# A change to a kernel

A Trainium2 kernel in raw Bass. Each change is traced through the code before it is run; then its result is given, and at the end why.

## The inputs

From the reference program:

~~~python
kernel_name = 'mk_seq_postln_d1_jaxref_r8_3449e5'
~~~

The reference program's inputs, by name, type and shape:

~~~text
L0_attn_x: float32 [2, 1024, 256]
L0_attn_Wq: float32 [256, 256]
L0_attn_Wk: float32 [256, 64]
L0_attn_Wv: float32 [256, 64]
L0_attn_Wo: float32 [256, 256]
L0_ffn_router_w: float32 [8, 256]
L0_ffn_gate_up_proj: float32 [8, 256, 1024]
L0_ffn_down_proj: float32 [8, 512, 256]
L0_ffn_shared_gate_w: float32 [256, 512]
L0_ffn_shared_up_w: float32 [256, 512]
L0_ffn_shared_down_w: float32 [512, 256]
~~~

## The kernel

This version passes the check below. Parts that the changes do not touch are left out, as marked.

~~~python
import concourse.bass as bass
from concourse import mybir
from contextlib import ExitStack
F32 = mybir.dt.float32
BF16 = mybir.dt.bfloat16
I32 = mybir.dt.int32
ALU = mybir.AluOpType
ACT = mybir.ActivationFunctionType
AX = mybir.AxisListType
P = 128
B, T, C = 2, 1024, 256
NTOK = B * T
NH, NG, D = 16, 4, 16
HG = NH // NG
NU = B * NG
E, H, I = 8, 256, 512
KC = C // P
NT = NTOK // P
CH = 512
NCH = NTOK // CH
TPC = CH // P
FC = I // P
NQ = T // P
M_ROWS, AL_ROWS = 3, 4
ROW0 = M_ROWS + AL_ROWS
Q_PART = (0, 0, 0, 1, 1, 2)
K_PART = (0, 1, 2, 0, 1, 0)
K_RUNS = ((0, 3), (3, 2), (5, 1))
TH0 = ROW0 + D * len(Q_PART)
SUBS = 32
TH = NQ * (P // SUBS - 1)
KROWS = TH0 + TH
assert KROWS <= P
SCALE = float(D) ** -0.5
EPS = 1e-5
MT = NTOK // P + E - 1
NZ = 4
VW = D + 1
VP = 32
STEP = 3
LOOPS = (NU - 2) // STEP
assert LOOPS * STEP == NU - 2
CF_ID, CF_SEL, CF_IOTA, CF_LE, CF_THR = 0, 128, 256, 264, 328
CF_J = CF_THR + NT
CF_TOK = CF_J + MT
CF_N = CF_TOK + NT
CB_ID, CB_MQK, CB_TRI, CB_ONE = 0, 128, 256, 384
CB_N = 512
def row_max_tiles():
    tiles = []
    for qi in range(NQ):
        w = min(qi + 1, 4) * P
        heads = [[0, 1, 2, 3]] if qi == 0 else [[0, 1], [2], [3]] if qi == 1 else [[h] for h in range(HG)]
        tiles += [(qi, hs[0], len(hs), 0, w, False) for hs in heads]
        if qi >= 4:
            w = (qi - 3) * P
            per = max(1, 4 * P // w) if w != 3 * P else 1
            tiles += [(qi, h, per, 4 * P, w, True) for h in range(0, HG, per)]
    return tiles
def prob_group(s):
    tiles = []
    for j in range(4):
        if s <= j:
            tiles.append((j, 0, j, s, s == 0, s == j))
        else:
            qi, i, at = NQ - 1 - j, s - j - 1, NQ - 2 - 2 * j
            kb = i if i < at else qi if i == at else i - 1
            tiles.append((j, 1, qi, kb, i == 0, s == GROUPS - 1))
    return sorted(tiles, key=lambda tile: tile[2] != tile[3])
def first_tiles(n):
    lots, i = len(JOBS) - FIRST_A, n - FIRST_A
    return range(i * (NA - 1) // lots, (i + 1) * (NA - 1) // lots)
JOBS = [(c, k) for c in (0, 1) for k in (0, 2)] + [(0, 1), (1, 1)] + [(c, k) for c in (2, 3) for k in (0, 2)] + [
    (2, 1), (3, 1)]
NJ = len(JOBS)
UNIT0_JOBS = 4
NP = 4
assert UNIT0_JOBS == NP and NJ % NP == 0
FIRST_A = 6
UNIT1_AT, LATE_AT, ACT_CASTS = 8, 9, 6
A_TILES = row_max_tiles()
NA = len(A_TILES) + 1
GROUPS = 9
SB = 3
LEAD, AHEAD = 2, 14
LONG, SHORT = "SMSMSMWMSM", "SMSMSMWMS"
ORDER = (SHORT, LONG) * 4 + (SHORT,)
assert NA % 2 == 0 and GROUPS % STEP == 0 and sum(o.count("M") for o in ORDER) == NA
def max_index(u, t, last=False):
    if t == NA - 1:
        return u * NA + NA - 1 if last else (u + 1) * NA + LEAD - 1
    if isinstance(u, int) and u == 0:
        return t
    return u * NA + (t - 1 if t < LEAD else t)
def max_stream(u):
    own = [(u, t) for t in range(NA - 1)]
    if u == 0:
        return own
    return own[:LEAD] + [(u - 1, NA - 1)] + own[LEAD:] + ([(u, NA - 1)] if u == NU - 1 else [])
def layer(nc, x_d, xT_d, wq_d, wk_d, wv_d, wo_d, rt_d, gu_d, dn_d, sg_d, su_d, sd_d, cf_d, cb_d, al_d, one_d, zero_d, thq_d, thk_d,
          out_d):
    with ExitStack() as ctx:
        def sb(name, shape, dt=F32):
            return ctx.enter_context(nc.sbuf_tensor(name, shape, dt))
        def sem(name):
            return ctx.enter_context(nc.semaphore(name))
        qparts_d = nc.dram_tensor("qparts", [3, NU * HG * D, T], BF16, kind="Internal").ap()
        kparts_d = nc.dram_tensor("kparts", [3, NU * D, T], BF16, kind="Internal").ap()
        yT_d = nc.dram_tensor("yT", [2, 4, VP, B * NH, P], F32, kind="Internal").ap()
        rden_d = nc.dram_tensor("rden", [B, 2, 4, NH, P], F32, kind="Internal").ap()
        xs_d = nc.dram_tensor("xs", [MT * P, C + 1], F32, kind="Internal").ap()
        acc_d = nc.dram_tensor("acc", [NTOK + NZ, C], F32, kind="Internal").ap()
        ps = ctx.enter_context(nc.psum_tensor("ps", [P, 8, 512], F32))
        wgu = sb("wgu", [P, E * KC * 2 * I])
        qk_or_dn = sb("qk_or_dn", [P, E * FC * H])
        qk16 = qk_or_dn[:, :].bitcast(BF16)
        Q6 = [qk16[:, i * HG * T:(i + 1) * HG * T].rearrange("p (h t) -> p h t", h=HG) for i in range(STEP)]
        k_at = STEP * HG * T
        K6 = [qk16[:, k_at + i * T:k_at + (i + 1) * T] for i in range(STEP)]
        wdn = qk_or_dn
        wsg = sb("wsg", [P, KC, I])
# ... lines 122 to 125 left out
        pr2 = probs[:, :, :].rearrange("p a b -> p (a b)")
        xTc = pr2[:, 0:NCH * KC * CH].rearrange("p (c k t) -> p c k t", c=NCH, k=KC)
        x1T = pr2[:, 0:KC * NTOK].rearrange("p (k t) -> p k t", k=KC)
        rows = sb("rows", [P, NT, C + 1])
        V_all = sb("V_all", [P, NU, NQ, VW])
        Vs = sb("Vs", [P, STEP, NQ, VP])
        yU = sb("yU", [P, 2, 512])
        wq = yU[:, 0, :].rearrange("p (k n) -> p k n", k=KC)
        wkv = yU[:, 1, 0:KC * P].rearrange("p (k n) -> p k n", k=KC)
        wo = sb("wo", [P, KC, C])
        rt = sb("rt", [P, KC, E])
        cf = sb("cf", [P, CF_N])
        cb = sb("cb", [P, CB_N], BF16)
        tmp = sb("tmp", [P, 4096 + 2 * (C + 1)])
        t16 = tmp[:, 0:NP * 3 * CH // 2].bitcast(BF16)
        parts0 = [t16[:, r * 3 * CH:(r + 1) * 3 * CH].rearrange("p (a t) -> p a t", a=3) for r in range(NP)]
        rest0 = [tmp[:, 3072 + r * CH:3072 + (r + 1) * CH] for r in range(2)]
        vT = tmp[NG * D:P, 4096:4096 + CH]
        yTc = [tmp[:, i * 1024:(i + 1) * 1024].rearrange("p (k t) -> p k t", k=KC) for i in range(3)]
        rdc = [tmp[0:NH, 3072 + i * CH:3072 + (i + 1) * CH] for i in range(2)]
        den = tmp[:, 4096:4096 + 256]
        hT = tmp[:, 0:2048].rearrange("p (f t) -> p f t", f=FC)
        hT0 = tmp[:, 3072:3584]
        sG = [tmp[:, 2048 + i * 512:2048 + (i + 1) * 512] for i in range(2)]
        esG = [tmp[:, i * 512:(i + 1) * 512] for i in range(2)]
        eh = [tmp[:, 1024 + i * 512:1024 + (i + 1) * 512] for i in range(2)]
        ehT = [tmp[:, 2048 + i * 512:2048 + (i + 1) * 512].rearrange("p (f t) -> p f t", f=FC) for i in range(2)]
        xs = [tmp[:, 4096 + i * (C + 1):4096 + (i + 1) * (C + 1)] for i in range(2)]
        xsT = [tmp[:, 3584 + i * 256:3584 + (i + 1) * 256].rearrange("p (k t) -> p k t", k=KC) for i in range(2)]
        z = [rows[:, i, 0:C] for i in range(NZ)]
        mx0 = sb("mx0", [P, HG, NQ])
        mx1 = sb("mx1", [P, HG, 4])
        mrest = sb("mrest", [P, HG * NQ])
        mparts = sb("mparts", [P, 3, HG * NQ], BF16)
        mrow = sb("mrow", [3 * HG * NQ, P], BF16)
        credit = sb("credit", [1, 8])
        bst = sb("bst", [P, NT, 6])
# ... lines 163 to 180 left out
        after = sb("after", [P, MT, E])
# ... lines 182 to 189 left out
        def hidden_part(c, f):
            return hT0 if f == 0 and c % 2 else hT[:, f, :]
        id16 = cb[:, CB_ID:CB_ID + P]
        mask_qk = cb[:, CB_MQK:CB_MQK + P]
        tri = cb[:, CB_TRI:CB_TRI + P]
        ones = cb[:, CB_ONE:CB_ONE + P]
        s_wq, s_w0, s_x, s_wo, s_wsh, s_wgu, s_wdn = (
            sem(n) for n in ("s_wq", "s_w0", "s_x", "s_wo", "s_wsh", "s_wgu", "s_wdn"))
        s_xT = [sem(f"s_xT{i}") for i in range(NCH)]
        s_prj, s_ph, s_pr, s_pm, s_pl, s_vT, s_vps, s_vev = (
            sem(n) for n in ("s_prj", "s_ph", "s_pr", "s_pm", "s_pl", "s_vT", "s_vps", "s_vev"))
        s_pw = [sem(f"s_pw{i}") for i in range(NP)]
        s_one, s_seen = [sem(f"s_one{i}") for i in range(STEP)], sem("s_seen")
        s_qk = [sem(f"s_qk{i}") for i in range(STEP)]
        s_vinit, s_vs = sem("s_vinit"), sem("s_vs")
        s_aps, s_amax, s_split, s_mparts, s_mrow = (
            sem(n) for n in ("s_aps", "s_amax", "s_split", "s_mparts", "s_mrow"))
        s_st, s_exp, s_mask, s_pv, s_yev = (sem(n) for n in ("s_st", "s_exp", "s_mask", "s_pv", "s_yev"))
        s_yst = [sem(f"s_yst{i}") for i in range(2)]
        s_den, s_rd, s_rds = sem("s_den"), sem("s_rd"), sem("s_rds")
        s_ch = [sem(f"s_ch{i}") for i in range(NCH)]
        s_rb, s_yn, s_op, s_res, s_bn, s_rstd, s_x1, s_tp, s_x1T, s_lg = (
            sem(n) for n in ("s_rb", "s_yn", "s_op", "s_res", "s_bn", "s_rstd", "s_x1", "s_tp", "s_x1T", "s_lg"))
        s_half = sem("s_half")
        s_zero, s_zf = sem("s_zero"), sem("s_zf")
        s_rt, s_oh, s_rank, s_ez, s_score, s_slot, s_xsc = (
            sem(n) for n in ("s_rt", "s_oh", "s_rank", "s_ez", "s_score", "s_slot", "s_xsc"))
        s_sc = sem("s_sc")
        s_g, s_u, s_sg, s_h, s_dn, s_acc = (sem(n) for n in ("s_g", "s_u", "s_sg", "s_h", "s_dn", "s_acc"))
        s_xs = [sem(f"s_xs{i}") for i in range(2)]
        s_et, s_ete, s_eg, s_eu, s_es, s_eh, s_eht, s_ehe, s_ed = (
            sem(n) for n in ("s_et", "s_ete", "s_eg", "s_eu", "s_es", "s_eh", "s_eht", "s_ehe", "s_ed"))
        s_accd, s_tok = (sem(n) for n in ("s_accd", "s_tok"))
        s_zin = [sem(f"s_zin{i}") for i in range(NZ)]
        s_z, s_zst, s_zmv, s_zrs, s_fin = (sem(n) for n in ("s_z", "s_zst", "s_zmv", "s_zrs", "s_fin"))
        s_out = [sem(f"s_out{i}") for i in range(NZ)]
        S_QK = 16 * (2 + len(Q_PART) + len(K_RUNS))
        def a_bank(u, t):
            if u == 0 and t < NA - 1:
                return t % 3
            return (0, 1, 7)[max_index(u, t, u == NU - 1) % 3]
        block = ctx.enter_context(nc.Block())
        @block.sync
        def _(sp):
            def wait_for(sem, value):
                sp.wait_ge(sem, value)
                sp.sem_inc(s_seen, 1)
            def load_unit(u, i):
                load_unit_head(u, i)
                load_unit_q(u, i)
                load_unit_k(u, i)
            def load_unit_head(u, i):
                sp.dma_start(Q6[i][0:M_ROWS, :, :].rearrange("p h t -> p (h t)"), zero_d).then_inc(s_qk[i], 16)
                sp.dma_start(K6[i][M_ROWS:ROW0, :], al_d[bass.ds(u * AL_ROWS, AL_ROWS), :]).then_inc(s_qk[i], 16)
            def load_unit_q(u, i):
                for s, part in enumerate(Q_PART):
                    r = ROW0 + s * D
                    sp.dma_start(Q6[i][r:r + D, :, :], qparts_d[part, bass.ds(u * HG * D, HG * D), :]
                                 .rearrange("(h d) t -> d h t", h=HG)).then_inc(s_qk[i], 16)
            def load_unit_k(u, i):
                for s, n in K_RUNS:
                    r = ROW0 + s * D
                    sp.dma_start(K6[i][r:r + n * D, :], kparts_d[0:n, bass.ds(u * D, D), :]).then_inc(s_qk[i], 16)
            def store_y(u, bank):
                wait_for(s_yev, u * 2 + (bank + 1 + 2))
                sp.dma_start(yT_d[bank].rearrange("j d h t -> (j d) h t")[:, bass.ds(u * HG, HG), :],
                             yU[:, bank, :].rearrange("p (h t) -> p h t", h=HG)).then_inc(s_yst[bank], 16)
            def max_rows(u, i, last=False):
                sp.wait_ge(s_amax, max_index(u, NA - 1, last) + 1)
                n = HG * NQ
                for p in range(3):
                    sp.dma_start(Q6[i][p:p + 1, :, :].rearrange("o h t -> o (h t)")
                                 .rearrange("o (a b) -> o a b", a=n),
                                 mrow[p * n:(p + 1) * n, :]).then_inc(s_mrow, 16)
            def load_den(b):
                sp.dma_start(den[:, b * P:(b + 1) * P],
                             yT_d[:, :, D, b * NH:(b + 1) * NH, :].rearrange("a j h t -> (a j) h t")
                             ).then_inc(s_den, 16)
            def store_rden(b):
                sp.wait_ge(s_rd, b + 1)
                sp.dma_start(rden_d[b].rearrange("a j h t -> (a j h) t"),
                             den[:, b * P:(b + 1) * P]).then_inc(s_rds, 16)
                sp.wait_ge(s_rds, 16 * (b + 1))
            def load_yT(c):
                b, n = c // 2, D // KC
                for kc in range(KC):
                    for j in range(TPC):
                        sp.dma_start(yTc[c % 3][:, kc, j * P:(j + 1) * P],
                                     yT_d[c % 2, j, kc * n:(kc + 1) * n, b * NH:(b + 1) * NH, :]
                                     ).then_inc(s_ch[c], 16)
            def load_rden(c):
                sp.dma_start(rdc[c % 2].rearrange("h (j t) -> h j t", j=TPC),
                             rden_d[c // 2, c % 2].rearrange("j h t -> h j t")).then_inc(s_ch[c], 16)
            def step(u, k, last=False, more=True):
                if more:
                    sp.wait_ge(s_pv, u * GROUPS + 3)
                    load_unit(u + 2, (k + 2) % STEP)
                store_y(u, 0)
                if not last:
                    max_rows(u + 1, (k + 1) % STEP, isinstance(u, int) and u == NU - 2)
                store_y(u, 1)
            def load_rows(i):
                sp.dma_start(Q6[i][M_ROWS:ROW0, :, :].rearrange("p h t -> p (h t)"), one_d).then_inc(s_one[i], 16)
                sp.dma_start(K6[i][0:M_ROWS, :], one_d[0:M_ROWS, 0:T]).then_inc(s_one[i], 16)
                sp.dma_start(Q6[i][TH0:KROWS, :, :].rearrange("p h t -> p (h t)"), thq_d).then_inc(s_one[i], 16)
                sp.dma_start(K6[i][TH0:KROWS, :], thk_d).then_inc(s_one[i], 16)
            def load_x(c):
                sp.dma_start(xTc[:, c], xT_d[:, c * CH:(c + 1) * CH].rearrange("(k p) t -> p k t", p=P)
                             ).then_inc(s_xT[c], 16)
            load_x(0)
            sp.dma_start(wq, wq_d.rearrange("(k p) n -> p k n", p=P)).then_inc(s_wq, 16)
            sp.dma_start(wkv[:, :, 0:NG * D], wk_d.rearrange("(k p) n -> p k n", p=P)).then_inc(s_w0, 16)
            sp.dma_start(wkv[:, :, NG * D:P], wv_d.rearrange("(k p) n -> p k n", p=P)).then_inc(s_w0, 16)
            load_x(1)
            sp.dma_start(cf[:], cf_d).then_inc(s_w0, 16)
            sp.dma_start(cb[:], cb_d).then_inc(s_w0, 16)
            load_x(2)
            load_x(3)
            load_rows(0)
            load_unit_head(0, 0)
            for n in range(NJ):
                sp.wait_ge(s_pl, n + 1)
                c, k = JOBS[n]
                b, col = c // 2, (c % 2) * CH
                if k < 2:
                    r, m, dst = b * NH * D + k * P, P, qparts_d
                else:
                    r, m, dst = b * NG * D, NG * D, kparts_d
                sp.dma_start(dst[:, r:r + m, col:col + CH].rearrange("a r t -> r a t"),
                             parts0[n % NP][0:m, :, :]).then_inc(s_pw[n % NP], 16)
                if n == UNIT0_JOBS - 1:
                    for i in range(NP):
                        sp.wait_ge(s_pw[i], 16)
                    load_unit_k(0, 0)
                    load_unit_q(0, 0)
                    load_rows(1)
                    load_unit_head(1, 1)
                if n == UNIT1_AT:
                    load_unit_k(1, 1)
                if n == UNIT1_AT + 1:
                    load_unit_q(1, 1)
                    load_rows(2)
            for i in range(NP):
                sp.wait_ge(s_pw[i], 16 * NJ // NP)
            max_rows(0, 0)
            with sp.Fori(0, LOOPS, 1) as it:
                for k in range(STEP):
                    step(it * STEP + k, k)
            for u in range(LOOPS * STEP, NU):
                step(u, u % STEP, last=(u == NU - 1), more=False)
                if u == NU - 2:
                    load_den(0)
                    store_rden(0)
                    for c in range(2):
# ... lines 344 to 359 left out
            def load_tile(j, k):
                sp.dma_start(xs[k], xs_d[bass.ds(j * P, P), :]).then_inc(s_xs[k], 16)
            acc_t = acc_d[0:NTOK, :].rearrange("(n p) c -> p n c", p=P)
            for c in range(NCH):
                v = slice(c * TPC, (c + 1) * TPC)
                if c == NCH - 1:
                    sp.wait_ge(s_sc, 16 * NT)
# ... lines 367 to 376 left out
                sp.wait_ge(s_out[i], 16 * ((MT + NZ - 1 - i) // NZ))
        @block.tensor
        def _(pe):
            pe.wait_ge(s_wq, 16)
            def job(n):
                c, k = JOBS[n]
                pe.wait_ge(s_xT[c], 16)
                if n >= 4:
                    pe.wait_ge(s_pr, n - 3)
                    if JOBS[n - 4][1] == 2:
                        pe.wait_ge(s_vT, JOBS[n - 4][0] + 1)
                for kc in range(KC):
                    w = wq[:, kc, k * P:(k + 1) * P] if k < 2 else wkv[:, kc, :]
                    mm = pe.matmul(ps[:, 4 + n % 4, :], w, xTc[:, c, kc, :], start=kc == 0, stop=kc == KC - 1)
                mm.then_inc(s_prj, 1)
            def values(c):
                pe.wait_ge(s_vT, c + 1)
                if c >= 1:
                    pe.wait_ge(s_vev, c)
                for t in range(TPC):
                    mm = pe.transpose(ps[:, 3, t * NG * D:(t + 1) * NG * D], vT[:, t * P:(t + 1) * P],
                                      cf[NG * D:P, CF_ID + NG * D:CF_ID + P])
                mm.then_inc(s_vps, 1)
            def max_tile(u, k, t):
                bank = a_bank(u, t)
                i = max_index(u, t, u == NU - 1)
                if i >= 3:
                    pe.wait_ge(s_amax, i - 2)
                if t == NA - 1:
                    pe.wait_ge(s_mparts, u + 1)
                    pe.transpose(ps[0:3 * HG * NQ, bank, 0:P // 2].bitcast(BF16),
                                 mparts[:, :, :].rearrange("p a b -> p (a b)"), id16).then_inc(s_aps, 1)
                    return
                qi, h0, nh, k0, w, _ = A_TILES[t]
                diag = qi * P - k0
                for i in range(nh):
                    q = Q6[k][0:KROWS, h0 + i, qi * P:(qi + 1) * P]
                    o = ps[:, bank, i * w:(i + 1) * w]
                    masked = diag < w
                    mm = pe.matmul(o, q, K6[k][0:KROWS, k0:k0 + w], start=True, stop=not masked)
                    if masked:
                        mm = pe.matmul(o[:, diag:diag + P], id16, mask_qk, start=False, stop=True)
                mm.then_inc(s_aps, 1)
            def score(u, s, p):
                k, i = u % STEP, u * (4 * GROUPS) + 4 * s + p
                _, _, qi, kb, _, _ = prob_group(s)[p]
                if s == 0 and p == 0:
                    pe.wait_ge(s_mrow, u * 48 + 48)
                    pe.wait_ge(s_vs, u + 1)
                pe.wait_ge(s_exp, i + 1)
                o = ps[:, 4 + i % SB, :]
                pe.matmul(o, K6[k][0:KROWS, kb * P:(kb + 1) * P], Q6[k][0:KROWS, :, qi * P:(qi + 1) * P],
                          start=True, stop=True).then_inc(s_st, 1)
            def weigh(u, s):
                pe.wait_ge(s_exp, u * (4 * GROUPS) + 4 * s + 4 + SB)
                if s <= 1:
                    pe.wait_ge(s_yev, u * 2 + s + 1)
                if s < GROUPS - 1:
                    pe.wait_ge(s_mask, u * (GROUPS - 1) + s + 1)
                for p, (j, bank, _, kb, begins, ends) in enumerate(prob_group(s)):
                    mm = pe.matmul(ps[32 * j:32 * j + VP, 2 + bank, :], Vs[:, u % STEP, kb, :],
                                   probs[:, 4 * (s % 3) + p, :], start=begins, stop=ends, skip_group_check=True)
                mm.then_inc(s_pv, 1)
            def some(todo, n):
                for v, t in todo[:n]:
                    if t == 0:
                        if v < STEP:
                            pe.wait_ge(s_one[v], 64)
                        pe.wait_ge(s_qk[v % STEP], S_QK * (v // STEP + 1))
                    max_tile(v, v % STEP, t)
                del todo[:n]
            def step(u):
                todo = max_stream(u + 1)[AHEAD:] if u + 1 < NU else []
                if u + 2 < NU:
                    todo += max_stream(u + 2)[:AHEAD]
                for s in range(1, GROUPS + 1):
                    at = 0
                    for c in ORDER[s - 1]:
                        if c == "M":
                            some(todo, 1)
                        elif c == "W":
                            weigh(u, s - 1)
                        elif s < GROUPS or u + 1 < NU:
                            score(u + s // GROUPS, s % GROUPS, at)
                            at += 1
                assert not todo
            for n in range(NJ):
                if n == 1:
                    pe.wait_ge(s_w0, 16 * 4)
                job(n)
                if n and JOBS[n - 1][1] == 2:
                    values(JOBS[n - 1][0])
                if n == FIRST_A + 1:
                    pe.wait_ge(s_one[0], 64)
                    pe.wait_ge(s_qk[0], S_QK)
                if n > FIRST_A:
                    for t in first_tiles(n - 1):
                        max_tile(0, 0, t)
            for t in first_tiles(NJ - 1):
                max_tile(0, 0, t)
            some(max_stream(1)[:AHEAD], AHEAD)
            for p in range(4):
                score(0, 0, p)
            for u in range(NU):
                step(u)
            def spread(c):
                pe.wait_ge(s_ch[c], 16 * (KC * TPC + 1))
                if c >= 2:
                    pe.wait_ge(s_yn, c - 1)
                pe.matmul(ps[:, c % 2, :], sel, rdc[c % 2], start=True, stop=True).then_inc(s_rb, 1)
            def project(c):
                pe.wait_ge(s_yn, c + 1)
                for t in range(TPC):
                    n = c * TPC + t
                    at = TPC - 1 - t if c % 2 else t
                    if n >= 2:
                        pe.wait_ge(s_res, n - 1)
# ... lines 494 to 513 left out
            def gate_up(n):
                c, f = n // FC, n % FC
                if n >= 2:
                    pe.wait_ge(s_h, n - 1)
                for w, bank, done in ((wsg, 0, s_g), (wsu, 1, s_u)):
                    for kc in range(KC):
                        mm = pe.matmul(ps[:, bank + 2 * (n % 2), :], w[:, kc, f * P:(f + 1) * P],
                                       x1T[:, kc, c * CH:(c + 1) * CH], start=kc == 0, stop=kc == KC - 1)
                    mm.then_inc(done, 1)
            def down(c):
                pe.wait_ge(s_h, FC * (c + 1))
                for t in range(TPC):
                    n = c * TPC + t
                    if n >= 2:
                        pe.wait_ge(s_acc, n - 1)
                    for f in range(FC):
                        mm = pe.matmul(ps[:, 4 + n % 2, 0:H], hidden_part(c, f)[:, t * P:(t + 1) * P], wsd[:, f, :],
                                       start=f == 0, stop=f == FC - 1)
                    mm.then_inc(s_dn, 1)
            def rows_T(j):
                k = j % 2
                pe.wait_ge(s_xs[k], (j // 2 + 1) * 16)
                if j >= 1:
                    pe.wait_ge(s_ete, j)
                for kc in range(KC):
                    mm = pe.transpose(ps[:, 6, kc * P:(kc + 1) * P], xs[k][:, kc * P:(kc + 1) * P], idf)
                mm.then_inc(s_et, 1)
# ... lines 541 to 593 left out
            def hidden_T(j):
                k = j % 2
                pe.wait_ge(s_eh, j + 1)
                if j >= 2:
                    pe.wait_ge(s_ehe, j - 1)
                for f in range(FC):
                    mm = pe.transpose(ps[:, 4 + k, f * P:(f + 1) * P], eh[k][:, f * P:(f + 1) * P], idf)
                mm.then_inc(s_eht, 1)
            def expert_down(j):
                pe.wait_ge(s_ehe, j + 1)
                if j >= 1:
                    pe.wait_ge(s_z, j)
                for f in range(FC):
                    mm = pe.matmul(ps[:, 7, 0:H], ehT[j % 2][:, f, :],
                                   wdn[:, bass.ds(experts[j] * (FC * H) + f * H, H)],
                                   start=f == 0, stop=f == FC - 1)
                mm.then_inc(s_ed, 1)
# ... lines 611 to 622 left out
        def _(act):
            def put_values(c):
                act.wait_ge(s_vps, c + 1)
                b = c // 2
                for t in range(TPC):
                    kb = (c % 2) * TPC + t
                    ins = act.activation(V_all[:, b * NG:(b + 1) * NG, kb, 0:D],
                                         ps[:, 3, t * NG * D:(t + 1) * NG * D].rearrange("p (g d) -> p g d", g=NG),
                                         ACT.Copy)
                ins.then_inc(s_vev, 1)
            later_loads = [(x_all[:], x_d, s_x), (wo[:], wo_d, s_wo), (rt[:], rt_d, s_wo), (wsg[:], sg_d, s_wsh),
                           (wsu[:], su_d, s_wsh), (wsd[:], sd_d, s_wsh)]
            def cast_rest(n):
                m = P if JOBS[n][1] < 2 else NG * D
                act.wait_ge(s_pr, n + 1)
                act.activation(parts0[n % NP][0:m, 1, :], rest0[n % 2][0:m, :], ACT.Copy).then_inc(s_pm, 1)
            for n in range(NJ):
                c, k = JOBS[n]
                m = P if k < 2 else NG * D
                act.wait_ge(s_prj, n + 1)
                if n >= NP:
                    act.wait_ge(s_pw[n % NP], 16 * (n // NP))
                act.activation(parts0[n % NP][0:m, 0, :], ps[0:m, 4 + n % 4, :], ACT.Copy).then_inc(s_ph, 1)
                i = 2 * (n - LATE_AT)
                for dst, src, done in later_loads[i:i + 2] if i >= 0 else []:
                    act.dma_start(dst, src.rearrange("(k p) n -> p k n", p=P)).then_inc(done, 16)
                if k == 2:
                    if c >= 1:
                        act.wait_ge(s_vps, c)
                    act.activation(vT, ps[NG * D:P, 4 + n % 4, :], ACT.Copy).then_inc(s_vT, 1)
                if n and JOBS[n - 1][1] == 2:
                    put_values(JOBS[n - 1][0])
                if n >= ACT_CASTS:
                    cast_rest(n)
            def weights(u, s):
                for p in range(4):
                    act.wait_ge(s_st, u * (4 * GROUPS) + 4 * s + p + 1)
                    if p == 0:
                        act.wait_ge(s_pv, u * GROUPS + s + 1)
                    act.activation(probs[:, 4 * (s % 3) + p, :], ps[:, 4 + (4 * s + p) % SB, :], ACT.Exp, scale=SCALE
                                   ).then_inc(s_exp, 1)
            def step(u, last=False):
                for s in range(1, GROUPS):
                    weights(u, s)
                    if s == 4:
                        act.wait_ge(s_pv, u * GROUPS + 4 + 3)
                        act.wait_ge(s_yst[0], u * 16 + 16)
                        act.activation(yU[:, 0, :], ps[:, 2, :], ACT.Copy).then_inc(s_yev, 1)
                if not last:
                    weights(u + 1, 0)
                act.wait_ge(s_pv, u * GROUPS + GROUPS + 3)
                act.wait_ge(s_yst[1], u * 16 + 16)
                act.activation(yU[:, 1, :], ps[:, 3, :], ACT.Copy).then_inc(s_yev, 1)
            weights(0, 0)
            with act.Fori(0, LOOPS, 1) as it:
                for k in range(STEP):
                    step(it * STEP + k)
            for u in range(LOOPS * STEP, NU):
                step(u, last=u == NU - 1)
            for c in range(NCH):
                for kc in range(KC):
                    act.wait_ge(s_tp, KC * c + kc + 1)
                    act.activation(x1T[:, kc, c * CH:(c + 1) * CH], ps[:, 4 + kc, :], ACT.Copy).then_inc(s_x1T, 1)
            act.wait_ge(s_rt, 2)
            act.activation(score[:], top[:], ACT.Exp, scale=-1.0).then_inc(s_ez, 1)
# ... lines 688 to 692 left out
            def rows_T(j):
                k = j % 2
                act.wait_ge(s_et, j + 1)
                if j >= 2:
                    act.wait_ge(s_eu, j - 1)
                act.activation(xsT[k].rearrange("p k t -> p (k t)"), ps[:, 6, 0:C], ACT.Copy).then_inc(s_ete, 1)
                act.activation(tok[:, j:j + 1], xs[k][:, C:C + 1], ACT.Copy).then_inc(s_tok, 1)
            def silu(j):
                k = j % 2
                act.wait_ge(s_eg, j + 1)
                if j >= 2:
                    act.wait_ge(s_eh, j - 1)
                act.activation(esG[k], ps[:, 2 * k, :], ACT.Silu).then_inc(s_es, 1)
            def hidden_T(j):
                k = j % 2
                act.wait_ge(s_eht, j + 1)
                if j >= 2:
                    act.wait_ge(s_ed, j - 1)
                act.activation(ehT[k].rearrange("p f t -> p (f t)"), ps[:, 4 + k, :], ACT.Copy).then_inc(s_ehe, 1)
            rows_T(0)
            rows_T(1)
# ... lines 714 to 721 left out
        def _(dve):
            def reduce_tile(u, t):
                qi, h0, nh, k0, w, second = A_TILES[t]
                dve.wait_ge(s_aps, max_index(u, t) + 1)
                o = mx1[:, h0:h0 + nh, qi - 4] if second else mx0[:, h0:h0 + nh, qi]
                dve.tensor_reduce(o, ps[:, a_bank(u, t), 0:nh * w].rearrange("p (h w) -> p h w", h=nh), AX.X,
                                  ALU.max).then_inc(s_amax, 1)
            for n in range(NJ):
                m = P if JOBS[n][1] < 2 else NG * D
                h, md, rest = parts0[n % NP][0:m, 0, :], parts0[n % NP][0:m, 1, :], rest0[n % 2][0:m, :]
                dve.wait_ge(s_ph, n + 1)
                if n >= 2:
                    dve.wait_ge(s_pl, n - 1)
                dve.tensor_tensor(rest, ps[0:m, 4 + n % 4, :], h, ALU.subtract).then_inc(s_pr, 1)
                if n < ACT_CASTS:
                    dve.wait_ge(s_pr, n + 1)
                    dve.tensor_copy(md, rest).then_inc(s_pm, 1)
                if n >= FIRST_A:
                    for t in first_tiles(n):
                        reduce_tile(0, t)
            dve.wait_ge(s_vev, NCH)
            dve.memset(credit[:, 0:1], 0.0).then_inc(s_exp, SB)
            dve.memset(credit[:, 1:2], 0.0).then_inc(s_pv, 3)
            dve.memset(credit[:, 2:3], 0.0).then_inc(s_yev, 2)
            dve.memset(credit[:, 3:4], 0.0).then_inc(s_yst[0], 16)
            dve.memset(credit[:, 4:5], 0.0).then_inc(s_yst[1], 16)
            def split_max(u):
                dve.wait_ge(s_amax, max_index(u, NA - 2) + 1)
                dve.tensor_tensor(mx0[:, :, 4:NQ], mx0[:, :, 4:NQ], mx1[:], ALU.max).then_inc(s_split, 1)
                dve.wait_ge(s_split, u * 4 + 1)
                m = mx0[:, :, :].rearrange("p h q -> p (h q)")
                dve.tensor_scalar(mparts[:, 0, :], m, -1.0, None, ALU.mult).then_inc(s_split, 1)
                dve.wait_ge(s_split, u * 4 + 2)
                dve.scalar_tensor_tensor(mrest[:], m, -1.0, mparts[:, 0, :], ALU.mult, ALU.subtract
                                         ).then_inc(s_split, 1)
                dve.wait_ge(s_split, u * 4 + 3)
                dve.tensor_copy(mparts[:, 1, :], mrest[:]).then_inc(s_split, 1)
                dve.wait_ge(s_split, u * 4 + 4)
                dve.tensor_tensor(mparts[:, 2, :], mrest[:], mparts[:, 1, :], ALU.subtract).then_inc(s_mparts, 1)
            def turned_max(u):
                dve.wait_ge(s_aps, max_index(u, NA - 1, u == NU - 1) + 1)
                if u > 0:
                    dve.wait_ge(s_mrow, u * 48)
                dve.tensor_copy(mrow[:], ps[0:3 * HG * NQ, a_bank(u, NA - 1), 0:P // 2].bitcast(BF16)
                                ).then_inc(s_amax, 1)
            split_max(0)
# ... lines 768 to 775 left out
            def invert(b):
                dve.wait_ge(s_den, 16 * (b + 1))
                dve.reciprocal(den[:, b * P:(b + 1) * P], den[:, b * P:(b + 1) * P]).then_inc(s_rd, 1)
            invert(0)
            def normalise(c):
                dve.wait_ge(s_rb, c + 1)
                dve.tensor_tensor(yTc[c % 3], yTc[c % 3], ps[:, c % 2:c % 2 + 1, :].broadcast_to([P, KC, CH]), ALU.mult
                                  ).then_inc(s_yn, 1)
            def residual(c):
                for n in range(c * TPC, (c + 1) * TPC):
                    dve.wait_ge(s_op, n + 1)
                    dve.tensor_tensor(x_all[:, n, :], ps[:, 2 + n % 2, 0:C], x_all[:, n, :], ALU.add).then_inc(s_res, 1)
                    dve.wait_ge(s_res, n + 1)
                    dve.bn_stats(bst[:, n, :], x_all[:, n, :]).then_inc(s_bn, 1)
                for i, n in enumerate(range(c * TPC, (c + 1) * TPC)):
                    dve.wait_ge(s_bn, 2 * TPC * c + i + 1)
                    dve.bn_aggr(mv[:, n, :], bst[:, n, :]).then_inc(s_bn, 1)
            def scale_rows(c):
                for n in range(c * TPC, (c + 1) * TPC):
                    ins = dve.tensor_scalar(x_all[:, n, :], x_all[:, n, :], mv[:, n, 0:1], rstd[:, n:n + 1],
                                            ALU.subtract, ALU.mult)
                return ins
# ... lines 798 to 810 left out
            def chain(ins):
                count[0] += 1
                ins.then_inc(s_rt, 1)
                dve.wait_ge(s_rt, count[0])
            def over_e(ap):
                return ap.rearrange("p (n o) -> p n o", o=1).broadcast_to([P, NT, E])
# ... lines 817 to 828 left out
            def hidden(n):
                c, f = n // FC, n % FC
                dve.wait_ge(s_sg, n + 1)
                dve.wait_ge(s_u, n + 1)
                if f == 0 and c >= 2:
                    dve.wait_ge(s_dn, TPC * (c - 1))
                elif f >= 1 and c >= 1:
                    dve.wait_ge(s_dn, TPC * c)
                dve.tensor_tensor(hidden_part(c, f), sG[n % 2], ps[:, 2 * (n % 2) + 1, :], ALU.mult).then_inc(s_h, 1)
# ... lines 838 to 873 left out
            def hidden_rows(j):
                k = j % 2
                dve.wait_ge(s_es, j + 1)
                dve.wait_ge(s_eu, j + 1)
                if j >= 2:
                    dve.wait_ge(s_eht, j - 1)
                dve.tensor_tensor(eh[k], esG[k], ps[:, 2 * k + 1, :], ALU.mult).then_inc(s_eh, 1)
            def add_rows(j):
                k = j % NZ
                dve.wait_ge(s_ed, j + 1)
                dve.wait_ge(s_zin[k], (j // NZ + 1) * 16)
                dve.tensor_tensor(z[k], ps[:, 7, 0:H], z[k], ALU.add).then_inc(s_z, 1)
                dve.wait_ge(s_z, j + 1)
                dve.bn_stats(zst[k][:], z[k]).then_inc(s_zst, 1)
                dve.wait_ge(s_zst, j + 1)
                dve.bn_aggr(zmv[k][:], zst[k][:]).then_inc(s_zmv, 1)
            def finish(j):
                k = j % NZ
                dve.wait_ge(s_zmv, j + 1)
                dve.wait_ge(s_zrs, 2 * j + 2)
                dve.tensor_scalar(z[k], z[k], zmv[k][:, 0:1], zrs[k][:], ALU.subtract, ALU.mult).then_inc(s_fin, 1)
            hidden_rows(0)
            for j in range(MT):
# ... lines 897 to 903 left out
        def _(pool):
            pool.memset(V_all[:, :, :, D:VW], 1.0).then_inc(s_vinit, 1)
            pool.memset(Vs[:], 0.0).then_inc(s_vinit, 1)
            pool.memset(rows[:, :, 0:C], 0.0).then_inc(s_zero, 1)
            for i in range(NZ):
                pool.memset(rows[:, i::NZ, C:C + 1], float(NTOK + i)).then_inc(s_zero, 1)
            pool.memset(half[:], -0.5).then_inc(s_half, 1)
            for n in range(NJ):
                m = P if JOBS[n][1] < 2 else NG * D
                pool.wait_ge(s_pm, n + 1)
                pool.tensor_tensor(parts0[n % NP][0:m, 2, :], rest0[n % 2][0:m, :], parts0[n % NP][0:m, 1, :],
                                   ALU.subtract).then_inc(s_pl, 1)
            pool.wait_ge(s_vinit, 2)
            pool.wait_ge(s_vev, NCH)
            def values(u, k):
                pool.tensor_copy(Vs[:, k, :, 0:VW], V_all[:, bass.ds(u, 1), :, :].rearrange("p o n d -> p (o n) d")
                                 ).then_inc(s_vs, 1)
            for u in range(2):
                values(u, u)
            def load_gate_up(e):
                pool.dma_start(wgu[:, e * KC * 2 * I:(e + 1) * KC * 2 * I].rearrange("p (k n) -> p k n", k=KC),
                               gu_d[e].rearrange("(k p) n -> p k n", p=P)).then_inc(s_wgu, 16)
            def zero_slots():
                pool.wait_ge(s_zero, 1 + NZ)
                xs_t = xs_d.rearrange("(n p) c -> p n c", p=P)
                pool.dma_start(xs_t[:, 0:NT, :], rows[:]).then_inc(s_zf, 16)
                pool.dma_start(xs_t[:, NT:MT, :], rows[:, 0:MT - NT, :]).then_inc(s_zf, 16)
                pool.dma_start(acc_d[NTOK:NTOK + NZ, :], rows[0:NZ, 0, 0:C]).then_inc(s_zf, 16)
            zero = pool.to_reg(0.0)
            def mask_probs(u, s):
                pool.wait_ge(s_exp, u * (4 * GROUPS) + 4 * s + 1 + SB)
                tile = probs[:, 4 * (s % 3), :].rearrange("p (h t) -> p h t", h=HG)
                pool.affine_select(tile, tile, [[0, HG], [1, P]], ALU.is_ge, zero, base=0, channel_multiplier=-1
                                   ).then_inc(s_mask, 1)
            for u in range(NU):
                for s in range(GROUPS - 1):
                    mask_probs(u, s)
                    if s == 1 and u + 2 < NU:
                        pool.wait_ge(s_pv, u * GROUPS + 3)
                        values(u + 2, (u + 2) % STEP)
                    if s == 3 and u == 1:
                        zero_slots()
                    if s in (3, 5) and 2 <= u < NU - 2:
                        load_gate_up(2 * u - 4 + s // 5)
            def inverse_root(c, done, value, out_sem, n_out):
                v = slice(c * TPC, (c + 1) * TPC)
                pool.wait_ge(done, value)
                pool.tensor_scalar(rstd[:, v], mv[:, v, 1], EPS, None, ALU.add).then_inc(s_half, 1)
                pool.wait_ge(s_half, n_out)
                pool.tensor_tensor(rstd[:, v], rstd[:, v], half[:, v], ALU.pow).then_inc(out_sem, 1)
# ... lines 954 to 968 left out
            def fetch(j):
                pool.wait_ge(s_tok, j + 1)
                if j >= NZ:
                    pool.wait_ge(s_out[j % NZ], (j // NZ) * 16)
                pool.indirect_dma_start(z[j % NZ], None, acc_d, bass.IndirectOffsetOnAxis(ap=tok[:, j:j + 1], axis=0)
                                        ).then_inc(s_zin[j % NZ], 16)
            def spread_of(j):
                k = j % NZ
                pool.wait_ge(s_zmv, j + 1)
                pool.tensor_scalar(zrs[k][:], zmv[k][:, 1:2], EPS, None, ALU.add).then_inc(s_zrs, 1)
                pool.wait_ge(s_zrs, 2 * j + 1)
                pool.tensor_tensor(zrs[k][:], zrs[k][:], half[:, 0:1], ALU.pow).then_inc(s_zrs, 1)
            def store(j):
                pool.wait_ge(s_fin, j + 1)
                pool.indirect_dma_start(out_d, bass.IndirectOffsetOnAxis(ap=tok[:, j:j + 1], axis=0), z[j % NZ], None
                                        ).then_inc(s_out[j % NZ], 16)
# ... lines 985 to 993 left out
def constants():
# ... lines 995 to 1014 left out
    rest = np.arange(T)[None, :] * slopes[:, None] / SCALE
# ... lines 1016 to 1018 left out
        rest = rest - al[:, p].astype(np.float64)
# ... lines 1020 to 1024 left out
    thq = np.tile(np.where(np.arange(T)[None, :] < at[:, None], -1e37, 0), (1, HG)).astype(bf16)
    return {"cf": cf, "cb": cb, "al": al, "one": one, "zero": zero, "thq": thq, "thk": thk}
def kernel(L0_attn_x, L0_attn_Wq, L0_attn_Wk, L0_attn_Wv, L0_attn_Wo, L0_ffn_router_w, L0_ffn_gate_up_proj,
# ... lines 1028 to 1041 left out
    aps = [nc.dram_tensor(f"in_{n}", a.shape, mybir.dt.from_np(a.dtype), kind="ExternalInput").ap()
           for n, a in arrays.items()]
    out = nc.dram_tensor("out", (NTOK + NZ, C), F32, kind="ExternalOutput").ap()
# ... lines 1045 to 1048 left out
~~~

## The check

Each version is built for the chip and then run in the instruction-level simulator with its race detector on. The run must end, and the outputs must be finite and agree with the reference within bounds. A version can fail by a data race, a semaphore race, a deadlock, NaN or inf, wrong values, a read of memory that it has not written, or a refusal by the build. The simulator fills memory that was never written with NaN and refuses most reads of bytes that still belong to an earlier tile.

## Change 1, to the kernel above

~~~diff
--- before.py
+++ after.py
@@ -73,13 +73,13 @@
 JOBS = [(c, k) for c in (0, 1) for k in (0, 2)] + [(0, 1), (1, 1)] + [(c, k) for c in (2, 3) for k in (0, 2)] + [
     (2, 1), (3, 1)]
 NJ = len(JOBS)
-UNIT0_JOBS = 4
-NP = 4
-assert UNIT0_JOBS == NP and NJ % NP == 0
-FIRST_A = 6
-UNIT1_AT, LATE_AT, ACT_CASTS = 8, 9, 6
+DIRECT = 4
+NP = 3
+FIRST_A, LATE_AT, ACT_CASTS = 4, 9, 6
+Q_AT, K_AT = (0, (3, 5), 4), (2, (0, 5), 1)
 A_TILES = row_max_tiles()
 NA = len(A_TILES) + 1
+HALF_A = min(t for t, tile in enumerate(A_TILES) if tile[0] >= NQ // 2)
 GROUPS = 9
 SB = 3
 LEAD, AHEAD = 2, 14
@@ -137,10 +137,12 @@
         cf = sb("cf", [P, CF_N])
         cb = sb("cb", [P, CB_N], BF16)
         tmp = sb("tmp", [P, 4096 + 2 * (C + 1)])
-        t16 = tmp[:, 0:NP * 3 * CH // 2].bitcast(BF16)
-        parts0 = [t16[:, r * 3 * CH:(r + 1) * 3 * CH].rearrange("p (a t) -> p a t", a=3) for r in range(NP)]
-        rest0 = [tmp[:, 3072 + r * CH:3072 + (r + 1) * CH] for r in range(2)]
-        vT = tmp[NG * D:P, 4096:4096 + CH]
+        t16 = tmp[:, 0:3 * 3 * CH // 2].bitcast(BF16)
+        parts0 = [t16[:, r * 3 * CH:(r + 1) * 3 * CH].rearrange("p (a t) -> p a t", a=3) for r in range(3)]
+        wide16 = wgu[:, 0:DIRECT * 3 * CH].bitcast(BF16)
+        wide = [wide16[:, n * 6 * CH:(n + 1) * 6 * CH].rearrange("p (s t) -> p s t", s=6) for n in range(DIRECT)]
+        vT = tmp[NG * D:P, 3840:3840 + CH]
+        rest0 = [tmp[:, 2304 + r * CH:2304 + (r + 1) * CH] for r in range(3)]
         yTc = [tmp[:, i * 1024:(i + 1) * 1024].rearrange("p (k t) -> p k t", k=KC) for i in range(3)]
         rdc = [tmp[0:NH, 3072 + i * CH:3072 + (i + 1) * CH] for i in range(2)]
         den = tmp[:, 4096:4096 + 256]
@@ -199,6 +201,8 @@
         s_prj, s_ph, s_pr, s_pm, s_pl, s_vT, s_vps, s_vev = (
             sem(n) for n in ("s_prj", "s_ph", "s_pr", "s_pm", "s_pl", "s_vT", "s_vps", "s_vev"))
         s_pw = [sem(f"s_pw{i}") for i in range(NP)]
+        s_copies, s_kw = sem("s_copies"), sem("s_kw")
+        s_dir = [[sem(f"s_dir{i}{c}") for c in range(2)] for i in range(2)]
         s_one, s_seen = [sem(f"s_one{i}") for i in range(STEP)], sem("s_seen")
         s_qk = [sem(f"s_qk{i}") for i in range(STEP)]
         s_vinit, s_vs = sem("s_vinit"), sem("s_vs")
@@ -224,6 +228,8 @@
         s_z, s_zst, s_zmv, s_zrs, s_fin = (sem(n) for n in ("s_z", "s_zst", "s_zmv", "s_zrs", "s_fin"))
         s_out = [sem(f"s_out{i}") for i in range(NZ)]
         S_QK = 16 * (2 + len(Q_PART) + len(K_RUNS))
+        def qk_count(v):
+            return 32 * (v % STEP < 2) + S_QK * (v // STEP + (v % STEP == 2))
         def a_bank(u, t):
             if u == 0 and t < NA - 1:
                 return t % 3
@@ -293,6 +299,27 @@
                 sp.dma_start(K6[i][0:M_ROWS, :], one_d[0:M_ROWS, 0:T]).then_inc(s_one[i], 16)
                 sp.dma_start(Q6[i][TH0:KROWS, :, :].rearrange("p h t -> p (h t)"), thq_d).then_inc(s_one[i], 16)
                 sp.dma_start(K6[i][TH0:KROWS, :], thk_d).then_inc(s_one[i], 16)
+            def direct_q(i, c):
+                n = JOBS.index((c, 0))
+                if i == 0:
+                    sp.wait_ge(s_copies, n + 1)
+                    sp.wait_ge(s_pl, n + 1)
+                for h in range(HG):
+                    r = (i * HG + h) * D
+                    sp.dma_start(Q6[i][ROW0:TH0, h, c * CH:(c + 1) * CH],
+                                 wide[n][r:r + D, :, :].rearrange("p s t -> p (s t)")).then_inc(s_dir[i][c], 16)
+            def direct_k(i, c):
+                n = JOBS.index((c, 2))
+                if i == 0:
+                    sp.wait_ge(s_copies, n + 1)
+                    sp.wait_ge(s_pl, n + 1)
+                sp.dma_start(K6[i][ROW0:TH0, c * CH:(c + 1) * CH],
+                             wide[n][i * D:(i + 1) * D, :, :].rearrange("p s t -> p (s t)")).then_inc(s_dir[i][c], 16)
+            def store_k(c):
+                n, r = JOBS.index((c, 2)), slice(2 * D, 4 * D)
+                sp.dma_start(kparts_d[0, r, c * CH:(c + 1) * CH], wide[n][r, K_AT[0], :]).then_inc(s_kw, 16)
+                sp.dma_start(kparts_d[1:3, r, c * CH:(c + 1) * CH].rearrange("a r t -> r a t"),
+                             wide[n][r, 0:2, :]).then_inc(s_kw, 16)
             def load_x(c):
                 sp.dma_start(xTc[:, c], xT_d[:, c * CH:(c + 1) * CH].rearrange("(k p) t -> p k t", p=P)
                              ).then_inc(s_xT[c], 16)
@@ -307,7 +334,17 @@
             load_x(3)
             load_rows(0)
             load_unit_head(0, 0)
-            for n in range(NJ):
+            for c in range(2):
+                for i in range(2):
+                    direct_q(i, c)
+                    direct_k(i, c)
+                if c == 0:
+                    load_rows(1)
+                    load_unit_head(1, 1)
+            for c in range(2):
+                store_k(c)
+            load_rows(2)
+            for n in range(DIRECT, NJ):
                 sp.wait_ge(s_pl, n + 1)
                 c, k = JOBS[n]
                 b, col = c // 2, (c % 2) * CH
@@ -317,21 +354,10 @@
                     r, m, dst = b * NG * D, NG * D, kparts_d
                 sp.dma_start(dst[:, r:r + m, col:col + CH].rearrange("a r t -> r a t"),
                              parts0[n % NP][0:m, :, :]).then_inc(s_pw[n % NP], 16)
-                if n == UNIT0_JOBS - 1:
-                    for i in range(NP):
-                        sp.wait_ge(s_pw[i], 16)
-                    load_unit_k(0, 0)
-                    load_unit_q(0, 0)
-                    load_rows(1)
-                    load_unit_head(1, 1)
-                if n == UNIT1_AT:
-                    load_unit_k(1, 1)
-                if n == UNIT1_AT + 1:
-                    load_unit_q(1, 1)
-                    load_rows(2)
+            max_rows(0, 0)
+            sp.wait_ge(s_kw, 64)
             for i in range(NP):
-                sp.wait_ge(s_pw[i], 16 * NJ // NP)
-            max_rows(0, 0)
+                sp.wait_ge(s_pw[i], 16 * sum(n % NP == i for n in range(DIRECT, NJ)))
             with sp.Fori(0, LOOPS, 1) as it:
                 for k in range(STEP):
                     step(it * STEP + k, k)
@@ -383,6 +409,8 @@
                 pe.wait_ge(s_xT[c], 16)
                 if n >= 4:
                     pe.wait_ge(s_pr, n - 3)
+                    if n - 4 < DIRECT:
+                        pe.wait_ge(s_copies, n - 3)
                     if JOBS[n - 4][1] == 2:
                         pe.wait_ge(s_vT, JOBS[n - 4][0] + 1)
                 for kc in range(KC):
@@ -439,10 +467,13 @@
                 mm.then_inc(s_pv, 1)
             def some(todo, n):
                 for v, t in todo[:n]:
+                    if t == 0 and v < STEP:
+                        pe.wait_ge(s_one[v], 64)
+                    if t == 0 and v < 2:
+                        for c in range(2):
+                            pe.wait_ge(s_dir[v][c], 16 * (HG + 1))
                     if t == 0:
-                        if v < STEP:
-                            pe.wait_ge(s_one[v], 64)
-                        pe.wait_ge(s_qk[v % STEP], S_QK * (v // STEP + 1))
+                        pe.wait_ge(s_qk[v % STEP], qk_count(v))
                     max_tile(v, v % STEP, t)
                 del todo[:n]
             def step(u):
@@ -460,6 +491,11 @@
                             score(u + s // GROUPS, s % GROUPS, at)
                             at += 1
                 assert not todo
+            def first_max(n):
+                for t in first_tiles(n):
+                    if t in (0, HALF_A):
+                        pe.wait_ge(s_dir[0][t // HALF_A], 16 * (HG + 1))
+                    max_tile(0, 0, t)
             for n in range(NJ):
                 if n == 1:
                     pe.wait_ge(s_w0, 16 * 4)
@@ -468,12 +504,10 @@
                     values(JOBS[n - 1][0])
                 if n == FIRST_A + 1:
                     pe.wait_ge(s_one[0], 64)
-                    pe.wait_ge(s_qk[0], S_QK)
+                    pe.wait_ge(s_qk[0], qk_count(0))
                 if n > FIRST_A:
-                    for t in first_tiles(n - 1):
-                        max_tile(0, 0, t)
-            for t in first_tiles(NJ - 1):
-                max_tile(0, 0, t)
+                    first_max(n - 1)
+            first_max(NJ - 1)
             some(max_stream(1)[:AHEAD], AHEAD)
             for p in range(4):
                 score(0, 0, p)
@@ -632,17 +666,20 @@
                 ins.then_inc(s_vev, 1)
             later_loads = [(x_all[:], x_d, s_x), (wo[:], wo_d, s_wo), (rt[:], rt_d, s_wo), (wsg[:], sg_d, s_wsh),
                            (wsu[:], su_d, s_wsh), (wsd[:], sd_d, s_wsh)]
-            def cast_rest(n):
-                m = P if JOBS[n][1] < 2 else NG * D
-                act.wait_ge(s_pr, n + 1)
-                act.activation(parts0[n % NP][0:m, 1, :], rest0[n % 2][0:m, :], ACT.Copy).then_inc(s_pm, 1)
             for n in range(NJ):
                 c, k = JOBS[n]
                 m = P if k < 2 else NG * D
                 act.wait_ge(s_prj, n + 1)
-                if n >= NP:
-                    act.wait_ge(s_pw[n % NP], 16 * (n // NP))
-                act.activation(parts0[n % NP][0:m, 0, :], ps[0:m, 4 + n % 4, :], ACT.Copy).then_inc(s_ph, 1)
+                if n < DIRECT:
+                    high = (Q_AT if k < 2 else K_AT)[0]
+                    act.activation(wide[n][0:m, high, :], ps[0:m, 4 + n % 4, :], ACT.Copy).then_inc(s_ph, 1)
+                    act.activation(wide[n][0:m, high + 1:high + 3, :],
+                                   ps[0:m, 4 + n % 4:5 + n % 4, :].broadcast_to([m, 2, CH]), ACT.Copy
+                                   ).then_inc(s_copies, 1)
+                else:
+                    if n >= DIRECT + NP:
+                        act.wait_ge(s_pw[n % NP], 16 * ((n - DIRECT) // NP))
+                    act.activation(parts0[n % NP][0:m, 0, :], ps[0:m, 4 + n % 4, :], ACT.Copy).then_inc(s_ph, 1)
                 i = 2 * (n - LATE_AT)
                 for dst, src, done in later_loads[i:i + 2] if i >= 0 else []:
                     act.dma_start(dst, src.rearrange("(k p) n -> p k n", p=P)).then_inc(done, 16)
@@ -653,7 +690,8 @@
                 if n and JOBS[n - 1][1] == 2:
                     put_values(JOBS[n - 1][0])
                 if n >= ACT_CASTS:
-                    cast_rest(n)
+                    act.wait_ge(s_pr, n + 1)
+                    act.activation(parts0[n % NP][0:m, 1, :], rest0[n % 3][0:m, :], ACT.Copy).then_inc(s_pm, 1)
             def weights(u, s):
                 for p in range(4):
                     act.wait_ge(s_st, u * (4 * GROUPS) + 4 * s + p + 1)
@@ -728,14 +766,21 @@
                                   ALU.max).then_inc(s_amax, 1)
             for n in range(NJ):
                 m = P if JOBS[n][1] < 2 else NG * D
-                h, md, rest = parts0[n % NP][0:m, 0, :], parts0[n % NP][0:m, 1, :], rest0[n % 2][0:m, :]
+                rest = rest0[n % 3][0:m, :]
+                high, middle, _ = Q_AT if JOBS[n][1] < 2 else K_AT
+                h = wide[n][0:m, high, :] if n < DIRECT else parts0[n % NP][0:m, 0, :]
                 dve.wait_ge(s_ph, n + 1)
-                if n >= 2:
-                    dve.wait_ge(s_pl, n - 1)
+                if n >= 3:
+                    dve.wait_ge(s_pl, n - 2)
                 dve.tensor_tensor(rest, ps[0:m, 4 + n % 4, :], h, ALU.subtract).then_inc(s_pr, 1)
                 if n < ACT_CASTS:
                     dve.wait_ge(s_pr, n + 1)
-                    dve.tensor_copy(md, rest).then_inc(s_pm, 1)
+                if n < DIRECT:
+                    md = wide[n][0:m, middle[0]:middle[1] + 1:middle[1] - middle[0], :]
+                    dve.tensor_copy(md, rest.rearrange("p (o t) -> p o t", o=1).broadcast_to([m, 2, CH])
+                                    ).then_inc(s_pm, 1)
+                elif n < ACT_CASTS:
+                    dve.tensor_copy(parts0[n % NP][0:m, 1, :], rest).then_inc(s_pm, 1)
                 if n >= FIRST_A:
                     for t in first_tiles(n):
                         reduce_tile(0, t)
@@ -911,8 +956,12 @@
             for n in range(NJ):
                 m = P if JOBS[n][1] < 2 else NG * D
                 pool.wait_ge(s_pm, n + 1)
-                pool.tensor_tensor(parts0[n % NP][0:m, 2, :], rest0[n % 2][0:m, :], parts0[n % NP][0:m, 1, :],
-                                   ALU.subtract).then_inc(s_pl, 1)
+                _, middle, low = Q_AT if JOBS[n][1] < 2 else K_AT
+                if n < DIRECT:
+                    lo, md = wide[n][0:m, low, :], wide[n][0:m, middle[0], :]
+                else:
+                    lo, md = parts0[n % NP][0:m, 2, :], parts0[n % NP][0:m, 1, :]
+                pool.tensor_tensor(lo, rest0[n % 3][0:m, :], md, ALU.subtract).then_inc(s_pl, 1)
             pool.wait_ge(s_vinit, 2)
             pool.wait_ge(s_vev, NCH)
             def values(u, k):
~~~

### Trace

1. Hunks in order.
 - Constants: `NP` 4→3, `DIRECT = 4`, `FIRST_A` 6→4, new `Q_AT`, `K_AT`, `HALF_A`.
 - `tmp` re-cut: three `parts0`, three `rest0`, `vT` moved; `wide` laid over `wgu`.
 - Semaphores `s_copies`, `s_kw`, `s_dir[2][2]`, and `qk_count`.
 - SP: `direct_q`, `direct_k`, `store_k`; the store loop starts at job 4; `max_rows(0, 0)` moves ahead of the `s_pw` waits.
 - PE: waits on `s_copies`, `s_dir`, `qk_count`; `first_max`.
 - ACT: high part plus doubled copy for jobs 0–3; cast inlined.
 - DVE: doubled middle part, `rest0[n % 3]`. Pool: low part into `wide`.

2. Do the six slots still pair the right products? Q has high in 0,1,2, middle in 3 and 5, low in 4. K has high in 2,3,4, middle in 0 and 5, low in 1. Slotwise that gives (0,1),(0,2),(0,0),(1,0),(2,0),(1,1), the same set as `Q_PART` with `K_PART`. The DVE slices `3:6:2` and `0:6:5` hit (3,5) and (0,5). The products are the same six.

3. Do Q and K rows line up after the direct copy? The source `wide[n][r:r+D]` is [16, 3072], in flat order d, s, t. The destination `Q6[i][ROW0:TH0, h, ...]` is 96 rows of 512, so row 7 + 6d + s receives (d, s). `direct_k` uses the same order, so the contraction matches. The element count is 49152 on both sides. Unequal shapes on a DMA already occur in `load_unit_k`, [3,16,1024] into [48,1024], but with equal last dims; here 512 meets 3072, a small build doubt. Each side takes partitions from dim 0 only, which is the form the Trainium skill's DMA page asks for.

4. Coverage: `r = (i * HG + h) * D` runs 0 to 112, all heads of units 0 and 1, which are columns 0–127 of `wq` (k = 0). Four heads by two chunks fill Q6 rows 7–102, and K6 is filled by two chunks. Units 2 and 3 of batch 0 take Q from jobs 4 and 5 (k = 1) through `qparts_d`. Their K rows 32–63 come from `store_k`: slot 2 to part 0, slots 0:2 (middle, low) to parts 1:3. No later load reads an unwritten DRAM row.

5. Space: `wide` takes 4·3·512 = 6144 of 16384 columns of `wgu`. `parts0` ends at 2304, `rest0` spans 2304–3840, `vT` 3840–4352, inside 4610. None of these overlap.

6. Is `wgu` overwritten early? Pool's first `load_gate_up` is at u = 2, behind `s_exp` of unit 2. Those scores follow PE's waits on `s_dir[0]` and `s_dir[1]` at 80 each. They also follow `s_qk[2]`, fed by SP loads issued after `sp.wait_ge(s_kw, 64)`. All readers of `wide` have landed; four stores of 16 make 64.

7. Direct DMA inputs: `s_pl >= n + 1` carries `s_ph`, `s_pr`, `s_pm` for the job, and `s_copies >= n + 1` carries slots high+1 and high+2. The i = 1 copies and `store_k` come after these waits on SP. Job indices (0,0)=0, (0,2)=1, (1,0)=2, (1,2)=3 agree with the counts.

8. Ring of three: jobs 4..11 use slots 1,2,0,1,2,0,1,2. At n = 7 ACT waits `s_pw[1]` at 16 (job 4); at n = 10, 32 (jobs 4, 7); at n = 11, `s_pw[2]` at 32. Final sums are 2, 3 and 3 increments of 16. For `rest0`, DVE at n waits `s_pl` n − 2, meaning Pool finished job n − 3; that job's middle cast preceded it through `s_pm`. The reuse is covered.

9. `qk_count`: v=0 and 1 give 32 (two head DMAs), v=2 gives 176, v=3 gives 208, v=5 gives 352. SP issues exactly those totals. Every `s_dir` wait is for the full 5·16, so no partial fill can satisfy it.

10. First maxima: A_TILES counts are 1, 3, 4, 4, then 5, 6, 8, 8, so 39 tiles and `HALF_A` = 12. Tiles 0–11 touch only Q and K columns below 512, covered by `s_dir[0][0]`; tile 12 waits `s_dir[0][1]`. `first_tiles` uses 8 lots: n=4 gives 0–3, n=6 gives 9–13, n=11 gives 34–38. PE emits lot n − 1 after job n; DVE reduces lot n after subtracting job n. Both run in the same order.

11. Can the earlier maxima deadlock? At PE n = 5, job 5 needs `s_pr` 2, `s_copies` 2, `s_vT` 1, all from earlier jobs. Tile 0 needs SP's direct copies, which need only `s_pl` 2. DVE stalls in lot 4 until PE emits it; Pool already has jobs 0–4. At n = 7, tile 12 needs `s_pl` 4, independent of those tiles. ACT at n = 6 waits `s_pr` 7, reached after lot 5, emitted by PE after job 6. `max_rows(0, 0)` waits `s_amax` 42, which needs unit 1's tiles; their `s_dir[1]`, `s_one[1]` and `s_qk[1]` DMAs are already issued. No cycle.

12. PSUM release: `job(n)` for n = 4..7 waits `s_copies` n − 3 as well as `s_pr`, so ACT's second read precedes PE's overwrite. Bank 7 is taken by index 41 after `s_amax` 39, which follows DVE's job 11 subtract. Scores in banks 4–6 wait for the `s_exp` credit after the DVE loop.

13. Two readers of one bank: ACT's doubled copy reads `ps[0:m, 4 + n % 4]` after the activation that raised `s_ph`, while DVE, released by that same `s_ph`, reads the same partitions in its subtract. Nothing orders these two reads. The Trainium skill's PSUM page counts ScalarE-read with VectorE-read on one bank and quadrant as a collision. The earlier `vT` read overlapped DVE's only on partitions 64–127 against 0–63 for K jobs, other quadrants. So this overlap is new and nearly certain in time. The bytes read are unchanged either way, so an access-order detector finds no conflicting write; a detector that also counts read pairs per bank and quadrant would stop here.

14. Operands: ACT's and DVE's doubled outputs are 3-D bf16 in SBUF, broadcasts have step 0, and Pool touches only SBUF. Semaphores grow by five net. Lines left out in `constants`, `kernel`, `route`, `project` and `expert_up` are not judged.

15. Weighing: dataflow, counts, ring reuse and queue order close. The riskiest new memory use is `wide` over `wgu`, closed by `sp.wait_ge(s_kw, 64)` and the `s_dir` waits. What remains is the read-with-read overlap of step 13, harmful on the chip but carrying no write, and the DMA shapes of step 3. A pass is the likelier forecast, with a bank conflict as the main alternative.

Verdict before the run: it passes the check (chance of passing: 75 in 100).

### Result

The version failed with a data race.

~~~text
PsumBankConflict: PSUM bank conflict (core 0): DVE READ(ps) and the earlier Activation READ(ps) both use PSUM bank 4, partitions 0-31, and nothing orders them: the earlier instruction is Activation instruction #2 and engine DVE is only synchronized with Activation instructions through #1.
Prior Instruction I-4745 : ACT Activation out=[dt.bfloat16@wgu_set+512:[[32768, 128], [1, 1024]]] in=[dt.float32@ps_set+2048:[[4096, 128], [0, 2], [1, 512]], 0, 1, 0] func=ActivationFunctionType.Copy  update:S[s_copies]++1
Current Instruction I-5866 : DVE TensorTensor wait:S[s_ph]>=1 out=[dt.float32@tmp_set+2304:[[4610, 128], [1, 512]]] in=[dt.float32@ps_set+2048:[[4096, 128], [1, 512]], dt.bfloat16@wgu_set:[[32768, 128], [1, 512]]] op=AluOpType.subtract  update:S[s_pr]++1
  F
~~~

## Trying a fix

Step 13 named it. For job 0, I-4745 is ACT's doubled copy from PSUM bank 4, which raises `s_copies`; I-5866 is DVE's subtract from that bank, waiting only for `s_ph` at 1, Activation #1. Jobs 1, 2 and 3 repeat it. DVE must also wait for `s_copies` at n + 1.

~~~diff
--- before.py
+++ after.py
@@ -771,4 +771,6 @@
                 h = wide[n][0:m, high, :] if n < DIRECT else parts0[n % NP][0:m, 0, :]
                 dve.wait_ge(s_ph, n + 1)
+                if n < DIRECT:
+                    dve.wait_ge(s_copies, n + 1)
                 if n >= 3:
                     dve.wait_ge(s_pl, n - 2)
~~~

ACT raises `s_copies` once per direct job, so n + 1 means that job's second read has ended before DVE's subtract. No cycle arises: the copy needs only `s_prj` and ACT's queue order. The later `vT` read takes partitions 64–127 while DVE reads 0–63, which are other quadrants. No count or space changes. The remaining risk is a fault in the direct loads or the earlier maxima that the first stop hid, or one in a left-out line. Chance of passing: 86 in 100.

The patched version passed the check.

The run confirms that `dve.wait_ge(s_copies, n + 1)` clears the conflict and that the check finds no other fault; the patched version was not run on a chip. It cures the fault and gives up one overlap: DVE's subtract for jobs 0–3 now starts after ACT's doubled copy. "DVE must also wait for `s_copies`" is too strong: raising `s_ph` on the doubled copy instead would give the same order.

## Why change 1 failed

The deciding rule is in the Trainium skill's PSUM page: two engines on one bank and quadrant at the same time conflict, reads against reads included. A chip would be exposed too: the page measured such a read pair raising `PSUM_COLLISION`, with colliding reads mostly returning wrong data. This kernel on a chip: not run.

Before the change ACT read a job's bank over DVE's partitions only once, in the activation that raised `s_ph`.

The trace in hindsight. Steps 13 and 15 discounted the pair that step 13 had found. "The bytes read are unchanged either way" is false as a defence: the skill page that step cites says colliding reads return wrong data, with no write needed. Step 13 left open a detector that "also counts read pairs per bank and quadrant"; step 15, with "carrying no write", took it unchecked that the detector needs a write. Step 15 called the overlap "harmful on the chip" and still forecast a pass.

Step 12 credits PE's `s_copies` wait with releasing the bank. That is right, but it orders PE after ACT and leaves ACT against DVE open.

Step 11's "which need only `s_pl` 2" is incomplete: `direct_q` and `direct_k` also wait for `s_copies`, at 2 for tile 0 and at 4 for tile 12. ACT raises those counts in its direct jobs, before any maximum is needed, so the finding of no cycle stands.

The recounted figures hold: 39 tiles, `HALF_A` 12, `qk_count` 32, 176, 208 and 352, ring sums 2, 3 and 3. The DMA shape doubt in step 3 did not surface: the failing version reached the simulator, and the patched version, with the same DMAs, passed.

To carry over. When a change adds a second PSUM read on one engine after the increment that releases another engine's read, check whether both touch the same bank and 32-partition quadrant; ScalarE and VectorE reads that nothing orders conflict there with no write involved.
